# A change to a kernel

A Trainium2 kernel in raw Bass. Each change is traced through the code before it is run; then its result is given, and at the end why.

## The inputs

From the reference program:

~~~python
kernel_name = 'mk_gnn_resnorm_d4_gnn_r32_586bf6'
~~~

The reference program's inputs, by name, type and shape:

~~~text
x: float32 [3125, 128]
src: int32 [53125]
dst: int32 [53125]
edge_attr_128: float32 [53125, 128]
L0_gnn_eps1: float32 []
L0_gnn_w1a: float32 [128, 128]
L0_gnn_b1a: float32 [128]
L0_gnn_g1: float32 [128]
L0_gnn_bt1: float32 [128]
L0_gnn_w1b: float32 [128, 128]
L0_gnn_b1b: float32 [128]
L0_gnn_eps2: float32 []
L0_gnn_w2a: float32 [128, 128]
L0_gnn_b2a: float32 [128]
L0_gnn_g2: float32 [128]
L0_gnn_bt2: float32 [128]
L0_gnn_w2b: float32 [128, 128]
L0_gnn_b2b: float32 [128]
L1_gnn_msg_W1: float32 [384, 128]
L1_gnn_msg_b1: float32 [128]
L1_gnn_msg_W2: float32 [128, 128]
L1_gnn_msg_b2: float32 [128]
L1_gnn_upd_W1: float32 [256, 128]
L1_gnn_upd_b1: float32 [128]
L1_gnn_upd_W2: float32 [128, 128]
L1_gnn_upd_b2: float32 [128]
L1_gnn_ln_gamma: float32 [128]
L1_gnn_ln_beta: float32 [128]
L2_gnn_W1: float32 [3, 256, 256]
L2_gnn_b1: float32 [3, 256]
L2_gnn_gamma: float32 [3, 256]
L2_gnn_beta: float32 [3, 256]
L2_gnn_W2: float32 [3, 128, 256]
L2_gnn_b2: float32 [3, 128]
L3_gnn_W1: float32 [128, 128]
L3_gnn_b1: float32 [128]
L3_gnn_W2: float32 [128, 128]
L3_gnn_b2: float32 [128]
~~~

## The kernel

This version passes the check below. Parts that the changes do not touch are left out, as marked.

~~~python
from contextlib import ExitStack
import concourse.bass as bass
from concourse import mybir
F32 = mybir.dt.float32
I32 = mybir.dt.int32
ALU = mybir.AluOpType
ACT = mybir.ActivationFunctionType
AX = mybir.AxisListType
D = 128
N_NODES = 3125
N_TILES = -(-N_NODES // D)
NP = N_TILES * D
N_EDGES = 53125
GC = 4
GE = GC * D
NG = -(-N_EDGES // GE)
EP = NG * GE
WIN = 64
N_WIN = NP // WIN
UNROLL = 8
E_SLOTS = 4
LAG = 2
EPS = 1e-5
TINY = 1e-30
N_LAYERS2 = 3
WEIGHTS, _at = {}, 0
for _n, _w in ([("w1a", 1), ("w1b", 1), ("w2a", 1), ("w2b", 1), ("msg_xs", 1), ("msg_xd", 1), ("msg_e", 1),
                ("msg_2", 1), ("upd_x", 1), ("upd_a", 1), ("upd_2", 1), ("sage1", 1), ("sage2", 1)]
# ... lines 29 to 32 left out
W_COLS = _at
COLS = ["b1a", "g1", "bt1", "b1b", "b2a", "g2", "bt2", "b2b", "upd_b1", "upd_b2", "sage_b1", "sage_b2"] + [
    f"{k}{l}{h}" for l in range(N_LAYERS2) for k in ("b", "g", "bt") for h in (0, 1)]
ROWS = ["msg_b1", "msg_b2", "ln_g", "ln_b"] + [f"eo_b{l}" for l in range(N_LAYERS2)]
class Count:
    def __init__(self, sem, by=1):
        self.sem, self.by, self.n = sem, by, 0
    def mark(self, ins):
        ins.then_inc(self.sem, self.by)
        self.n += self.by
        return (self.sem, self.n)
    def now(self):
        return (self.sem, self.n)
def wait(eng, *marks):
    for sem, value in marks:
        eng.wait_ge(sem, value)
def hold(eng, *marks):
    for mark in marks:
        wait(eng, mark)
        eng.nop(nofuse=True)
def build(nc, x_n, x_t, e_t, src_g, dst_g, dst_p, dst_row, weights, cols, rows, eps, out, stop_at=None):
    pe, dve, act, pool, sp = nc.tensor, nc.vector, nc.scalar, nc.gpsimd, nc.sync
    with ExitStack() as ctx:
        def sb(name, shape, dt=F32):
            return ctx.enter_context(nc.sbuf_tensor(name, shape, dt))
        def sem(name):
            return ctx.enter_context(nc.semaphore(name))
        def dram(name, shape):
            return nc.dram_tensor(name, shape, F32, kind="Internal").ap()
        w_all = sb("w_all", [D, W_COLS])
        col_all = sb("col_all", [D, len(COLS)])
        row_all = sb("row_all", [D, len(ROWS) * D])
        eps_sb = sb("eps_sb", [D, 2])
        ident = sb("ident", [D, D])
        ones = sb("ones", [D, D])
        eps_c = sb("eps_c", [D, 1])
        node_no = sb("node_no", [D, NP])
# ... lines 70 to 72 left out
        dst_rel = sb("dst_rel", [D, NG * GC])
        w0_i = sb("w0_i", [1, LAG + NG], I32)
        any_wide = sb("any_wide", [1, 1], I32)
        small = sb("small", [D, 64])
        diag = sb("diag", [D, D])
        xT = sb("xT", [D, NP])
        xN = sb("xN", [D, N_TILES, D])
        acc = sb("acc", [D, 2, NP])
        deg = sb("deg", [1, NP])
        tA = sb("tA", [D, NP])
        tN = sb("tN", [D, N_TILES, 2 * D])
        vec = sb("vec", [D, 4 * N_TILES])
        m_half = sb("m_half", [D, UNROLL // 2, GC, 2 * D])
        e_ring = sb("e_ring", [D, E_SLOTS, GE])
        idx_ring = sb("idx_ring", [D, UNROLL, 2, GC], I32)
        oh_ring = sb("oh_ring", [D, 2, GC, WIN])
        oh_wide = sb("oh_wide", [D, GC, WIN])
        sq_ring = sb("sq_ring", [D, 2, GC * 2 * D])
        dst_ring = sb("dst_ring", [WIN, E_SLOTS, GE], I32)
        tabd_ring = sb("tabd_ring", [WIN, E_SLOTS, D])
        ohT_ring = sb("ohT_ring", [WIN, 2, GE])
        win_node = sb("win_node", [WIN, NG])
        win_ring = sb("win_ring", [WIN, 2, 2 * D])
        sums_row = sb("sums_row", [1, 512])
        sgn = sb("sgn", [D, 2 * D])
# ... lines 98 to 100 left out
        banks = ctx.enter_context(nc.psum_tensor("banks", [D, 4, 512], F32))
        acc_ps = ctx.enter_context(nc.psum_tensor("acc_ps", [D, 2, 512], F32))
        st_ps = ctx.enter_context(nc.psum_tensor("st_ps", [D, 512], F32))
        x_ps = ctx.enter_context(nc.psum_tensor("x_ps", [D, 512], F32))
        tab0 = dram("tab0", [NP, D])
        tabs = dram("tabs", [NP, D])
        tabd = dram("tabd", [NP, D])
        tab2 = dram("tab2", [NP, 2 * D])
        pre_dram = dram("pre_dram", [NG, D, GC * 2 * D])
        m_ring = [m_half[:, j, :, :] for j in range(UNROLL // 2)] + [
            tN[:, j * GC:(j + 1) * GC, :] for j in range(UNROLL // 2)]
        v_done, a_done, p_done, g_done = (Count(sem(s)) for s in ("v_done", "a_done", "p_done", "g_done"))
        loaded = Count(sem("loaded"), 16)
        table_w = Count(sem("table_w"), 16)
        out_w = Count(sem("out_w"), 16)
        idx_in = [Count(sem(f"idx_in{j}"), 16) for j in range(UNROLL)]
        e_in = [Count(sem(f"e_in{j}"), 16) for j in range(E_SLOTS)]
        rows_in = [Count(sem(f"rows_in{j}"), 16) for j in range(UNROLL)]
        pre_in = [Count(sem(f"pre_in{j}"), 16) for j in range(UNROLL)]
        pre_out = [Count(sem(f"pre_out{j}"), 16) for j in range(UNROLL)]
        e_relu = Count(sem("e_relu"))
        ve_mm = Count(sem("ve_mm"))
        pre = Count(sem("pre"))
        msg = Count(sem("msg"))
        sq = Count(sem("sq"))
        st_mm = Count(sem("st_mm"))
        sq_add = Count(sem("sq_add"))
        win_out = Count(sem("win_out"))
        win_t = Count(sem("win_t"))
        oh = Count(sem("oh"))
        ohT = Count(sem("ohT"))
        rows_x = [Count(sem(f"rows_x{j}"), 16) for j in range(UNROLL)]
        pre_x = Count(sem("pre_x"))
        sc_mm = Count(sem("sc_mm"))
        sc_add = Count(sem("sc_add"))
        oh_x, mm_x, add_x = (Count(sem(s)) for s in ("oh_x", "mm_x", "add_x"))
        def W(name, a=0, b=None):
            at, width = WEIGHTS[name]
            return w_all[:, at + a:at + (width if b is None else b)]
        def col(name):
            i = COLS.index(name)
            return col_all[:, i:i + 1]
        def row(name):
            i = ROWS.index(name)
            return row_all[:, i * D:(i + 1) * D]
        for q, (c, k) in enumerate(((sc_mm, UNROLL), (st_mm, UNROLL), (sq, UNROLL), (ve_mm, E_SLOTS), (pre, 2), (sc_add, 2),
                                 (sq_add, 2), (ohT, E_SLOTS), (win_out, 2), (win_t, 2))):
            pool.memset(small[:, 16 + q:17 + q], 0.0).then_inc(c.sem, k)
            c.n = k
        g_done.mark(pool.memset(small[:, 0:1], 0.0))
        for dst, src in ((dst_i[:, :], dst_p), (xN[:, :, :], x_n.rearrange("(t p) f -> p t f", p=D)),
                         (row_all[:, :], rows.partition_broadcast(D).rearrange("p a f -> p (a f)")),
                         (eps_sb[:, :], eps.partition_broadcast(D).rearrange("p a f -> p (a f)"))):
            loaded.mark(sp.dma_start(dst, src))
        parts = [(xT[:, :], x_t), (col_all[:, :], cols)] + [
            (w_all[:, k * W_COLS // 6:(k + 1) * W_COLS // 6], weights[:, k * W_COLS // 6:(k + 1) * W_COLS // 6])
            for k in range(6)]
        for q, (dst, src) in zip(pre_out, parts):
            q.mark(act.dma_start(dst, src))
        in_ = (loaded.now(), *[q.now() for q in pre_out])
        wait(pool, g_done.now())
        g_done.mark(pool.iota(node_no_i[:, :], [[1, WIN]], base=0, channel_multiplier=0))
        g_done.mark(pool.iota(node_col_i[:, :], [[1, 1]], base=0, channel_multiplier=1))
        g_done.mark(pool.memset(ones[:, :], 1.0))
        g_done.mark(pool.memset(eps_c[:, :], EPS))
        z = g_done.mark(pool.memset(ident[:, :], 0.0))
        wait(pool, z)
        consts = g_done.mark(pool.affine_select(out=ident[:, :], in_=ident[:, :], compare_op=ALU.not_equal, fill=1.0,
                                                base=0, pattern=[[-1, D]], channel_multiplier=1))
# ... lines 170 to 182 left out
        t = v_done.mark(dve.tensor_tensor(big, big, dst_rel[:, :], ALU.add))
        wait(dve, t)
        gmm = tA[:, 512:512 + 2 * NG]
        v_done.mark(dve.tensor_reduce(gmm[:, 0:NG], big.rearrange("p (g k) -> p g k", k=GC), AX.X, ALU.min))
        t = v_done.mark(dve.tensor_reduce(gmm[:, NG:2 * NG], dst_rel[:, :].rearrange("p (g k) -> p g k", k=GC),
                                          AX.X, ALU.max))
        wait(pe, t, consts)
        for h in range(2):
            t = p_done.mark(pe.transpose(x_ps[0:NG, h * D:(h + 1) * D], gmm[:, h * NG:(h + 1) * NG], ident[:, :]))
        wait(dve, t)
        v_done.mark(dve.tensor_reduce(small[0:NG, 1:2], x_ps[0:NG, 0:D], AX.X, ALU.min))
        t = v_done.mark(dve.tensor_reduce(small[0:NG, 2:3], x_ps[0:NG, D:2 * D], AX.X, ALU.max))
        wait(dve, t)
# ... lines 196 to 204 left out
        part_i = node_col_i[0:WIN, :]
        part_no = v_done.mark(dve.tensor_copy(small[0:WIN, 10:11], part_i))
        t = v_done.mark(dve.tensor_scalar(small[0:NG, 5:6], x_ps[0:NG, 256:257], 0.0, None, ALU.is_equal))
        wait(dve, t)
        t = v_done.mark(dve.tensor_tensor(small[0:NG, 6:7], small[0:NG, 5:6], small[0:NG, 1:2], ALU.mult))
        wait(dve, t)
        t = v_done.mark(dve.tensor_scalar(diag[0:NG, 0:NG], ident[0:NG, 0:NG], small[0:NG, 6:7], None, ALU.mult))
        wait(pe, t)
        t = p_done.mark(pe.matmul(x_ps[:, 0:NG], ones[0:NG, :], diag[0:NG, 0:NG], start=True, stop=True))
        wait(dve, t)
        v_done.mark(dve.memset(w0_i[:, 0:LAG], 0))
        v_done.mark(dve.tensor_copy(w0_i[:, LAG:LAG + NG], x_ps[0:1, 0:NG]))
        wait(dve, part_no)
        v_done.mark(dve.tensor_scalar(small[0:WIN, 9:10], far, 4.0 * NP, small[0:WIN, 10:11], ALU.mult, ALU.add))
        wait(dve, v_done.now())
        v_done.mark(dve.tensor_scalar(win_node[:, :], x_ps[0:WIN, 0:NG], small[0:WIN, 9:10], None, ALU.add))
        d3 = dst_rel[:, :].rearrange("p (g k) -> p g k", k=GC)
        windows = v_done.mark(dve.tensor_tensor(d3, d3, x_ps[:, 0:NG].unsqueeze(2).to_broadcast([D, NG, GC]),
                                                ALU.subtract))
# ... lines 224 to 226 left out
        wide_p = pe.value_load(any_wide[0:1, 0:1], min_val=0, max_val=NG)
        wait(pool, windows)
        wide_g = pool.value_load(any_wide[0:1, 0:1], min_val=0, max_val=NG)
        wait(sp, windows)
        def load_idx(g, j, srcs, done):
            hold(sp, (done.sem, done.n + g - (UNROLL - 1)))
            for k, a in enumerate(srcs):
                sp.dma_start(idx_ring[:, j, k, :], a[bass.ds(g, 1), :, :].rearrange("a p k -> (a p) k")
                             ).then_inc(idx_in[j].sem, 16)
        def gather(i, j, tables, free):
            hold(pool, (idx_in[j].sem, idx_in[j].n + 16 * len(tables) * (i + 1)), *free)
            for k, t in enumerate(tables):
                gather_rows(j, k, t, rows_in)
        def gather_rows(j, k, table_at_width, done):
            table, at, width = table_at_width
            for c in range(GC):
                pool.indirect_dma_start(m_ring[j][:, c, at:at + width], None, table[:, :],
                                        bass.IndirectOffsetOnAxis(ap=idx_ring[:, j, k, c:c + 1], axis=0)
                                        ).then_inc(done[j].sem, 16)
        def rows_ready(i, j, tables=1):
            return (rows_in[j].sem, rows_in[j].n + 16 * GC * tables * (i + 1))
        def e_ready(i, j, loads=1):
            q = e_in[j % E_SLOTS]
            return (q.sem, q.n + 16 * loads * (i * (UNROLL // E_SLOTS) + j // E_SLOTS + 1))
        def load_e(g, j):
            hold(sp, (ve_mm.sem, ve_mm.n + g - (E_SLOTS - 1)))
            sp.dma_start(e_ring[:, j % E_SLOTS, :], e_t[:, bass.ds(g * GE, GE)]).then_inc(e_in[j % E_SLOTS].sem, 16)
        def window_start(g):
            return dve.value_load(w0_i[0:1, bass.ds(g + LAG, 1)], min_val=0, max_val=N_NODES - 1)
        def one_hot(g, j):
            wait(dve, (sc_mm.sem, sc_mm.n + g - 1))
            dve.tensor_tensor(oh_ring[:, j % 2, :, :], node_no[:, 0:WIN].unsqueeze(1).to_broadcast([D, GC, WIN]),
                              dst_rel[:, bass.ds(g * GC, GC)].unsqueeze(2).to_broadcast([D, GC, WIN]),
                              ALU.is_equal).then_inc(oh.sem, 1)
        def wide_mm(g, channels):
            with pe.If(wide_p > 0):
                with pe.Fori(1, N_WIN) as k:
                    at = g * (N_WIN - 1) + k
                    wait(pe, (oh_x.sem, oh_x.n + at))
                    for h, (lhs, m) in enumerate(channels):
                        for c in range(GC):
                            mm = pe.matmul(x_ps[0:m, h * WIN:(h + 1) * WIN], lhs(c), oh_wide[:, c, :],
                                           start=(c == 0), stop=(c == GC - 1))
                    mm.then_inc(mm_x.sem, 1)
        def wide_add(g, sums):
            with dve.If(wide_v > 0):
                with dve.Fori(1, N_WIN) as k:
                    at = g * (N_WIN - 1) + k
                    dve.tensor_tensor(oh_wide[:, :, :],
                                      node_no[:, bass.ds(k * WIN, WIN)].unsqueeze(1).to_broadcast([D, GC, WIN]),
                                      dst_rel[:, bass.ds(g * GC, GC)].unsqueeze(2).to_broadcast([D, GC, WIN]),
                                      ALU.is_equal).then_inc(oh_x.sem, 1)
                    wait(dve, (mm_x.sem, mm_x.n + at))
                    for h, (array, m) in enumerate(sums):
                        a = array[0:m, bass.ds(k * WIN, WIN)]
                        add = dve.tensor_tensor(a, a, x_ps[0:m, h * WIN:(h + 1) * WIN], ALU.add)
                    add.then_inc(add_x.sem, 1)
                    wait(dve, (add_x.sem, add_x.n + at))
        def segment_mm(g, j, ready, channels):
            wait(pe, *ready)
            wide_mm(g, channels)
            wait(pe, (oh.sem, oh.n + g + 1))
            wait(pe, (sc_add.sem, sc_add.n + g - 1))
            for h, (lhs, m) in enumerate(channels):
                for c in range(GC):
                    mm = pe.matmul(acc_ps[0:m, j % 2, h * WIN:(h + 1) * WIN], lhs(c), oh_ring[:, j % 2, c, :],
                                   start=(c == 0), stop=(c == GC - 1))
            mm.then_inc(sc_mm.sem, 1)
        def segment_add(g, w0, product, ps, sums):
            wait(dve, (product.sem, product.n + g + 1))
            wait(dve, (sc_add.sem, sc_add.n + g))
            for h, (array, m) in enumerate(sums):
                a = array[0:m, bass.ds(w0, WIN)]
                add = dve.tensor_tensor(a, a, ps[0:m, h * WIN:(h + 1) * WIN], ALU.add)
            add.then_inc(sc_add.sem, 1)
# ... lines 302 to 315 left out
        def window_out(g, j, halves):
            wait(act, (sc_mm.sem, sc_mm.n + g + 1))
            wait(act, (win_t.sem, win_t.n + g))
            act.copy(win_ring[:, j % 2, 0:halves * D], acc_ps[0:WIN, j % 2, 0:halves * D]).then_inc(win_out.sem, 1)
        def transpose_window(b, slot, halves):
            wait(pe, (win_out.sem, win_out.n + b))
            hold(pe, (sc_add.sem, sc_add.n + b))
            for h in range(halves):
                mm = pe.transpose(window_ps(slot)[:, h * WIN:(h + 1) * WIN],
                                  win_ring[:, slot, h * D:(h + 1) * D], ident[0:WIN, 0:WIN])
            mm.then_inc(win_t.sem, 1)
        def add_window(a, w0, slot, sums):
            wait(dve, (win_t.sem, win_t.n + a))
            wait(dve, (sc_add.sem, sc_add.n + a))
            for h, (array, m) in enumerate(sums):
                to = array[0:m, bass.ds(w0, WIN)]
                add = dve.tensor_tensor(to, to, window_ps(slot)[:, h * WIN:(h + 1) * WIN], ALU.add)
            add.then_inc(sc_add.sem, 1)
        def finish_windows(sums):
            transpose_window(NG, (NG + 1) % 2, len(sums))
            for a in range(NG, NG + LAG):
# ... lines 337 to 341 left out
        def segments_counted():
            for c in (oh, sc_mm, sc_add):
                c.n += NG
            for c in (oh_x, mm_x, add_x):
                c.n += NG * (N_WIN - 1)
        def rings_counted(idx=0, e=0, rows=0, pre_o=0, pre_i=0):
            for qs, k in ((idx_in, idx), (e_in, e), (rows_in, GC * rows), (pre_out, pre_o), (pre_in, pre_i)):
                for q in qs:
                    q.n += 16 * k * NG // len(qs)
        def clear_acc(halves):
            return [v_done.mark(dve.memset(acc[:, h, :], 0.0)) for h in range(halves)]
        def sum_neighbours(table, ready, with_degree=False):
            wait(dve, *clear_acc(1))
            wait(pool, *ready)
            wait(sp, sc_mm.now(), st_mm.now())
            sums = [(acc[:, 0, :], D)] + ([(deg, 1)] if with_degree else [])
            with nc.Fori(0, NG // UNROLL) as i:
                for j in range(UNROLL):
                    g = i * UNROLL + j
                    load_idx(g, j, [src_g], sc_mm)
                    gather(i, j, [(table, 0, D)], [(sc_mm.sem, sc_mm.n + g - (UNROLL - 1))])
                    wide_add(g, sums)
                    one_hot(g, j)
                    if j:
                        segment_add(g - 1, window_start(g - 1), sc_mm, acc_ps[:, (j - 1) % 2, :], sums)
                    chans = [(lambda c, j=j: m_ring[j][:, c, 0:D], D)] + (
                        [(lambda c: ones[:, 0:1], 1)] if with_degree else [])
                    segment_mm(g, j, [rows_ready(i, j)], chans)
                segment_add(g, window_start(g), sc_mm, acc_ps[:, j % 2, :], sums)
            rings_counted(idx=1, rows=1)
            segments_counted()
            return sc_add.now()
        bank_free = [None] * 4
        turn = [0]
        def bank():
            b = turn[0] % 4
            turn[0] += 1
            return b
        def blocks():
            return [(a, min(a + 512, NP)) for a in range(0, NP, 512)]
        def product_T(terms, ready, evacuate):
            wait(pe, *ready)
            marks = []
            for a, b in blocks():
                k = bank()
                if bank_free[k]:
                    wait(pe, bank_free[k])
                for n, (lhs, rhs) in enumerate(terms):
                    mm = pe.matmul(banks[:, k, 0:b - a], lhs, rhs[:, a:b], start=(n == 0), stop=(n == len(terms) - 1))
                done = p_done.mark(mm)
                marks.append((done, k, a, b))
                bank_free[k] = evacuate(banks[:, k, 0:b - a], a, b, done)
                last = bank_free[k]
            return last
        def to_act(out_, func, bias, scale=1.0):
            def evacuate(ps, a, b, done):
                wait(act, done)
                return a_done.mark(act.activation(out_[:, a:b], ps, func, bias=bias, scale=scale))
            return evacuate
        def turn_tiles(src_tile, out_block, ready):
            wait(pe, *ready)
            marks = []
            for t0 in range(0, N_TILES, 4):
                n = min(4, N_TILES - t0)
                k = bank()
                if bank_free[k]:
                    wait(pe, bank_free[k])
                for q in range(n):
                    done = p_done.mark(pe.transpose(banks[:, k, q * D:(q + 1) * D], src_tile(t0 + q), ident[:, :]))
# ... lines 411 to 419 left out
        def N_to_T(src3, out_, ready):
            marks = turn_tiles(lambda t: src3[:, t, :], lambda t0, n: out_[:, t0 * D:(t0 + n) * D], ready)
            wait(dve, *marks)
            return [v_done.mark(dve.memset(out_[:, N_NODES:NP], 0.0))]
        def write_table(src3, table, ready):
            wait(sp, *ready)
            return table_w.mark(sp.dma_start(table.rearrange("(t p) f -> p t f", p=D), src3))
        def node_product(src, rhs, width, ready, bias=None):
# ... lines 428 to 464 left out
        def add_and_norm(yT, ready):
            y3 = tN[:, :, 0:D]
            marks = T_to_N_wide(yT, ready)
            wait(dve, *marks)
            t = v_done.mark(dve.tensor_tensor(xN[:, :, :], xN[:, :, :], y3, ALU.add))
            return norm_N(xN[:, :, :], [t], y3)
        def T_to_N_wide(src, ready):
            wait(pe, *ready)
            marks = []
            for t0 in range(0, N_TILES, 4):
                n = min(4, N_TILES - t0)
                k = bank()
                if bank_free[k]:
                    wait(pe, bank_free[k])
                for q in range(n):
                    done = p_done.mark(pe.transpose(banks[:, k, q * D:(q + 1) * D],
                                                    src[:, (t0 + q) * D:(t0 + q + 1) * D], ident[:, :]))
                eng, cnt = (dve, v_done) if (t0 // 4) % 2 else (act, a_done)
                wait(eng, done)
                o, s = tN[:, t0:t0 + n, 0:D], banks[:, k, 0:n * D].rearrange("p (t f) -> p t f", f=D)
                bank_free[k] = cnt.mark(eng.tensor_copy(o, s) if eng is dve else eng.copy(o, s))
                marks.append(bank_free[k])
            return marks[-2:]
# ... lines 488 to 490 left out
        def gin(layer, inT, wa, ba, g_, bt, wb, bb, func, summed):
            a0 = acc[:, 0, :]
            hid = acc[:, 1, :]
            c = chan
            wait(dve, summed, one)
            t = v_done.mark(dve.scalar_tensor_tensor(out=a0, in0=inT[:, :], scalar=one_eps[:, layer:layer + 1], in1=a0,
                                                     op0=ALU.mult, op1=ALU.add))
            t = product_T([(W(wa), a0)], [t], to_act(hid, ACT.Identity, col(ba)))
            wait(dve, t)
            t = v_done.mark(dve.tensor_reduce(c[:, 0:1], hid[:, 0:N_NODES], AX.X, ALU.add))
            wait(dve, t)
            t = v_done.mark(dve.tensor_scalar(c[:, 1:2], c[:, 0:1], -1.0 / N_NODES, None, ALU.mult))
            wait(act, t)
            t = a_done.mark(act.activation(a0[:, 0:N_NODES], hid[:, 0:N_NODES], ACT.Square, bias=c[:, 1:2],
                                           accum_out=c[:, 2:3]))
            wait(act, t)
            t = a_done.mark(act.activation(c[:, 3:4], c[:, 2:3], ACT.Sqrt, bias=eps_c[:, :], scale=1.0 / N_NODES))
            wait(dve, t)
            t = v_done.mark(dve.reciprocal(c[:, 4:5], c[:, 3:4]))
            wait(dve, t)
            t = v_done.mark(dve.tensor_tensor(c[:, 5:6], c[:, 4:5], col(g_), ALU.mult))
            wait(dve, t)
            t = v_done.mark(dve.scalar_tensor_tensor(out=c[:, 6:7], in0=c[:, 1:2], scalar=c[:, 5:6], in1=col(bt),
                                                     op0=ALU.mult, op1=ALU.add))
            wait(act, t)
            t = a_done.mark(act.activation(a0, hid, ACT.Relu, bias=c[:, 6:7], scale=c[:, 5:6]))
            return product_T([(W(wb), a0)], [t], to_act(tA, func, col(bb)))
        s = sum_neighbours(x_n, list(in_), with_degree=True)
        t = gin(0, xT, "w1a", "b1a", "g1", "bt1", "w1b", "b1b", ACT.Relu, s)
        m = T_to_N_wide(tA, [t])
        t1 = write_table(tN[:, :, 0:D], tab0, m)
        s = sum_neighbours(tab0, [t1])
        t = gin(1, tA, "w2a", "b2a", "g2", "bt2", "w2b", "b2b", ACT.Identity, s)
        xn_ready = add_and_norm(tA, [t])
        xt_ready = N_to_T(xN, xT, [xn_ready])
        def block1(xn_ready, xt_ready):
            m = node_product(xT, W("msg_xs"), D, xt_ready)
            t = write_table(tN[:, :, 0:D], tabs, m)
# ... lines 529 to 534 left out
            t = write_table(tN[:, :, 0:D], tabd, [t])
            wait(dve, *clear_acc(1))
            wait(pool, t)
            start_windows()
            wait(sp, t, sc_mm.now(), st_mm.now())
            def load_window(g, j):
                slot = j % E_SLOTS
# ... lines 542 to 544 left out
                w0 = sp.value_load(w0_i[0:1, bass.ds(g + LAG, 1)], min_val=0, max_val=N_NODES - 1)
                sp.dma_start(tabd_ring[:, slot, :], tabd[bass.ds(w0, WIN), :]).then_inc(e_in[slot].sem, 16)
            def one_hot_T(i, j):
                g = i * UNROLL + j
                wait(dve, e_ready(i, j, loads=3))
                wait(dve, (ve_mm.sem, ve_mm.n + g - 1))
                dve.tensor_tensor(ohT_ring[:, j % 2, :], dst_ring[:, j % E_SLOTS, :],
                                  win_node[:, bass.ds(g, 1)].to_broadcast([WIN, GE]),
                                  ALU.is_equal).then_inc(ohT.sem, 1)
            def edge_product(i, j):
                g = i * UNROLL + j
# ... lines 556 to 625 left out
        def block2(xn_ready, xt_ready):
            hT, h_ready = xT, list(xt_ready)
            for l in range(N_LAYERS2):
# ... lines 629 to 785 left out
                for k in range(4):
                    bank_free[k] = sc_add.now()
                wait(pe, v_done.now(), sc_add.now())
                pe.matmul(x_ps[0:1, 0:D], SH[:, 0:1], W(f"eo_lo{l}"), start=True, stop=False)
                t = p_done.mark(pe.matmul(x_ps[0:1, 0:D], SH[:, 1:2], W(f"eo_hi{l}"), start=False, stop=True))
# ... lines 791 to 797 left out
                hT, h_ready = tA, [t]
                wait(dve, t)
            xn = add_and_norm(tA, h_ready)
            return xn, None
        def block3(xn_ready):
            t = write_table(xN[:, :, :], tab0, [xn_ready])
            for layer, (w, b) in enumerate((("sage1", "sage_b1"), ("sage2", "sage_b2"))):
                s = sum_neighbours(tab0, [t])
                t = product_T([(W(w), acc[:, 0, :])], [s], to_act(tA, ACT.Relu, col(b)))
                if layer == 0:
                    m = T_to_N_wide(tA, [t])
                    t = write_table(tN[:, :, 0:D], tab0, m)
            return add_and_norm(tA, [t])
        stages = [lambda: None]
        if stop_at is None or stop_at > 1:
            xn_ready, xt_ready = block1(xn_ready, xt_ready)
        if stop_at is None or stop_at > 2:
            xn_ready, _ = block2(xn_ready, xt_ready)
        if stop_at is None or stop_at > 3:
            xn_ready = block3(xn_ready)
        wait(sp, xn_ready)
        full = N_NODES // D
        out_w.mark(sp.dma_start(out[0:full * D, :].rearrange("(t p) f -> p t f", p=D), xN[:, 0:full, :]))
        out_w.mark(sp.dma_start(out[full * D:N_NODES, :], xN[0:N_NODES - full * D, full, :]))
        wait(sp, out_w.now(), table_w.now(), *[q.now() for q in pre_out])
WIDE_FROM = WIN
def kernel(**inputs):
    import numpy as np
    import concourse.bacc as bacc
    from concourse.bass_utils import run_bass_kernel_spmd
    a = {k: np.asarray(v) for k, v in inputs.items()}
    def padded(v, shape, fill):
        o = np.full(shape, fill, v.dtype)
        o[tuple(slice(0, n) for n in v.shape)] = v
        return o
    x = padded(a["x"], (NP, D), 0)
    src = padded(a["src"], (EP,), NP - 1).reshape(NG, GC, D)
    dst = padded(a["dst"], (EP,), -1).reshape(NG, GC, D)
    dst_ok = padded(a["dst"], (EP,), NP - 1).reshape(NG, GC, D)
    w = {"w1a": a["L0_gnn_w1a"], "w1b": a["L0_gnn_w1b"], "w2a": a["L0_gnn_w2a"], "w2b": a["L0_gnn_w2b"],
         "msg_xs": a["L1_gnn_msg_W1"][0:D], "msg_xd": a["L1_gnn_msg_W1"][D:2 * D], "msg_e": a["L1_gnn_msg_W1"][2 * D:],
         "msg_2": a["L1_gnn_msg_W2"], "upd_x": a["L1_gnn_upd_W1"][0:D], "upd_a": a["L1_gnn_upd_W1"][D:],
         "upd_2": a["L1_gnn_upd_W2"], "sage1": a["L3_gnn_W1"].T, "sage2": a["L3_gnn_W2"].T}
    c = {"b1a": a["L0_gnn_b1a"], "g1": a["L0_gnn_g1"], "bt1": a["L0_gnn_bt1"], "b1b": a["L0_gnn_b1b"],
         "b2a": a["L0_gnn_b2a"], "g2": a["L0_gnn_g2"], "bt2": a["L0_gnn_bt2"], "b2b": a["L0_gnn_b2b"],
         "upd_b1": a["L1_gnn_upd_b1"], "upd_b2": a["L1_gnn_upd_b2"], "sage_b1": a["L3_gnn_b1"], "sage_b2": a["L3_gnn_b2"]}
    r = {"msg_b1": a["L1_gnn_msg_b1"], "msg_b2": a["L1_gnn_msg_b2"], "ln_g": a["L1_gnn_ln_gamma"],
         "ln_b": a["L1_gnn_ln_beta"]}
    for l in range(N_LAYERS2):
        w1, w2 = a["L2_gnn_W1"][l].T, a["L2_gnn_W2"][l].T
        w |= {f"eh{l}": w1[0:D], f"ee{l}": w1[D:], f"eo_lo{l}": w2[0:D], f"eo_hi{l}": w2[D:]}
        for h in range(2):
            part = slice(h * D, (h + 1) * D)
            c |= {f"b{l}{h}": a["L2_gnn_b1"][l][part], f"g{l}{h}": a["L2_gnn_gamma"][l][part],
                  f"bt{l}{h}": a["L2_gnn_beta"][l][part]}
        r[f"eo_b{l}"] = a["L2_gnn_b2"][l]
    arrays = {
        "x_n": x, "x_t": x.T, "e_t": padded(a["edge_attr_128"], (EP, D), 0).T,
        "src_g": src.transpose(0, 2, 1), "dst_g": dst_ok.transpose(0, 2, 1),
        "dst_p": dst.reshape(NG * GC, D).T, "dst_row": dst.reshape(NG, GE),
        "weights": np.concatenate([w[k] for k in WEIGHTS], axis=1),
        "cols": np.stack([c[k] for k in COLS], axis=1), "rows": np.stack([r[k] for k in ROWS]),
        "eps": np.stack([a["L0_gnn_eps1"], a["L0_gnn_eps2"]]).reshape(1, 2),
    }
    arrays = {k: np.ascontiguousarray(v) for k, v in arrays.items()}
    nc = bacc.Bacc("TRN2", target_bir_lowering=False, num_devices=1)
    args = [nc.dram_tensor(k, v.shape, mybir.dt.from_np(v.dtype), kind="ExternalInput").ap() for k, v in arrays.items()]
    o = nc.dram_tensor("out", (N_NODES, D), F32, kind="ExternalOutput").ap()
    build(nc, *args, o)
    return run_bass_kernel_spmd(nc, [arrays], core_ids=[0]).results[0]["out"]
~~~

## The check

Each version is built for the chip and then run in the instruction-level simulator with its race detector on. The run must end, and the outputs must be finite and agree with the reference within bounds. A version can fail by a data race, a semaphore race, a deadlock, NaN or inf, wrong values, a read of memory that it has not written, or a refusal by the build. The simulator fills memory that was never written with NaN and refuses most reads of bytes that still belong to an earlier tile. The race detector takes semaphore waits and drains, with what follows from them, as order. Queue order serves between TensorE's matmuls and transposes, except in the row-tile case below; on another engine it does not order a compute instruction's write after an earlier compute instruction's read, whatever the distance. It also counts as data races, when nothing orders them, two engines on one PSUM bank and 32-partition quadrant, reads included; two matmuls from different row tiles of one tiling mode into one bank and quadrant; and two Pool instructions in which different Q7 cores both read or both write the same 16 partitions, the cores being counted from each operand's start partition. A wait on an engine's compute instruction covers its earlier compute instructions. Most reads of SBUF or PSUM bytes last written under another tensor's name are refused, padding included.

## Change 1, to the kernel above

~~~diff
--- before.py
+++ after.py
@@ -3,6 +3,8 @@
 from concourse import mybir
 F32 = mybir.dt.float32
 I32 = mybir.dt.int32
+BF16 = mybir.dt.bfloat16
+FP16 = mybir.dt.float16
 ALU = mybir.AluOpType
 ACT = mybir.ActivationFunctionType
 AX = mybir.AxisListType
@@ -19,6 +21,9 @@
 N_WIN = NP // WIN
 UNROLL = 8
 E_SLOTS = 4
+ADJ_WIN = 40
+ADJ_BLOCK = 320
+MAX_COUNT = 256
 LAG = 2
 EPS = 1e-5
 TINY = 1e-30
@@ -50,15 +55,15 @@
     for mark in marks:
         wait(eng, mark)
         eng.nop(nofuse=True)
-def build(nc, x_n, x_t, e_t, src_g, dst_g, dst_p, dst_row, weights, cols, rows, eps, out, stop_at=None):
+def build(nc, x_n, x_t, e_t, src_g, dst_g, dst_p, dst_row, src_p, weights, cols, rows, eps, out, stop_at=None):
     pe, dve, act, pool, sp = nc.tensor, nc.vector, nc.scalar, nc.gpsimd, nc.sync
     with ExitStack() as ctx:
         def sb(name, shape, dt=F32):
             return ctx.enter_context(nc.sbuf_tensor(name, shape, dt))
         def sem(name):
             return ctx.enter_context(nc.semaphore(name))
-        def dram(name, shape):
-            return nc.dram_tensor(name, shape, F32, kind="Internal").ap()
+        def dram(name, shape, dt=F32):
+            return nc.dram_tensor(name, shape, dt, kind="Internal").ap()
         w_all = sb("w_all", [D, W_COLS])
         col_all = sb("col_all", [D, len(COLS)])
         row_all = sb("row_all", [D, len(ROWS) * D])
@@ -88,6 +93,16 @@
         oh_ring = sb("oh_ring", [D, 2, GC, WIN])
         oh_wide = sb("oh_wide", [D, GC, WIN])
         sq_ring = sb("sq_ring", [D, 2, GC * 2 * D])
+        key = sb("key", [D, NG * GC])
+        lane = sb("lane", [D, NG * GC])
+        adj_at = sb("adj_at", [D, NG])
+        adj_at_i = sb("adj_at_i", [1, NG], I32)
+        carry_i = sb("carry_i", [1, NG], I32)
+        irregular = sb("irregular", [1, 1], I32)
+        key_no = sb("key_no", [D, ADJ_WIN * N_TILES], FP16)
+        ident_bf = sb("ident_bf", [D, D], BF16)
+        lane_ring = sb("lane_ring", [D, 2, GC, D], BF16)
+        adj_ring = sb("adj_ring", [D, 2, ADJ_WIN * N_TILES], BF16)
         dst_ring = sb("dst_ring", [WIN, E_SLOTS, GE], I32)
         tabd_ring = sb("tabd_ring", [WIN, E_SLOTS, D])
         ohT_ring = sb("ohT_ring", [WIN, 2, GE])
@@ -107,6 +122,16 @@
         tabd = dram("tabd", [NP, D])
         tab2 = dram("tab2", [NP, 2 * D])
         pre_dram = dram("pre_dram", [NG, D, GC * 2 * D])
+        adj = dram("adj", [D, NP, N_TILES], BF16)
+        def as_bf16(tile, size):
+            return tile.bitcast(BF16)[:, 0:size]
+        key_ring = [as_bf16(r, GC * ADJ_WIN * N_TILES).rearrange("p (c k) -> p c k", c=GC)
+                    for r in (e_ring.rearrange("p s e -> p (s e)"), sq_ring.rearrange("p s e -> p (s e)"))]
+        adj_in = [as_bf16(r, ADJ_BLOCK * N_TILES).rearrange("p (d t) -> p d t", t=N_TILES)
+                  for r in (m_half.rearrange("p j c f -> p (j c f)"), tN.rearrange("p t f -> p (t f)"))]
+        parts = [as_bf16(acc[:, 1, 0:NP // 2], NP), as_bf16(acc[:, 1, NP // 2:NP], NP),
+                 as_bf16(e_ring.rearrange("p s e -> p (s e)"), NP)]
+        parts = [r.rearrange("p (t f) -> p t f", f=D) for r in parts]
         m_ring = [m_half[:, j, :, :] for j in range(UNROLL // 2)] + [
             tN[:, j * GC:(j + 1) * GC, :] for j in range(UNROLL // 2)]
         v_done, a_done, p_done, g_done = (Count(sem(s)) for s in ("v_done", "a_done", "p_done", "g_done"))
@@ -116,6 +141,7 @@
         idx_in = [Count(sem(f"idx_in{j}"), 16) for j in range(UNROLL)]
         e_in = [Count(sem(f"e_in{j}"), 16) for j in range(E_SLOTS)]
         rows_in = [Count(sem(f"rows_in{j}"), 16) for j in range(UNROLL)]
+        rows_again = [Count(sem(f"rows_again{j}"), 16) for j in range(UNROLL)]
         pre_in = [Count(sem(f"pre_in{j}"), 16) for j in range(UNROLL)]
         pre_out = [Count(sem(f"pre_out{j}"), 16) for j in range(UNROLL)]
         e_relu = Count(sem("e_relu"))
@@ -130,6 +156,13 @@
         oh = Count(sem("oh"))
         ohT = Count(sem("ohT"))
         rows_x = [Count(sem(f"rows_x{j}"), 16) for j in range(UNROLL)]
+        key_oh = Count(sem("key_oh"))
+        adj_mm = Count(sem("adj_mm"))
+        adj_cp = Count(sem("adj_cp"))
+        adj_st = Count(sem("adj_st"), 16)
+        block_in = [Count(sem(f"block_in{k}"), 16) for k in range(2)]
+        block_mm = Count(sem("block_mm"))
+        block_out = Count(sem("block_out"))
         pre_x = Count(sem("pre_x"))
         sc_mm = Count(sem("sc_mm"))
         sc_add = Count(sem("sc_add"))
@@ -144,7 +177,7 @@
             i = ROWS.index(name)
             return row_all[:, i * D:(i + 1) * D]
         for q, (c, k) in enumerate(((sc_mm, UNROLL), (st_mm, UNROLL), (sq, UNROLL), (ve_mm, E_SLOTS), (pre, 2), (sc_add, 2),
-                                 (sq_add, 2), (ohT, E_SLOTS), (win_out, 2), (win_t, 2))):
+                                 (sq_add, 2), (ohT, E_SLOTS), (adj_mm, 2), (adj_cp, 2), (block_mm, 2), (block_out, 2), (win_out, 2), (win_t, 2))):
             pool.memset(small[:, 16 + q:17 + q], 0.0).then_inc(c.sem, k)
             c.n = k
         g_done.mark(pool.memset(small[:, 0:1], 0.0))
@@ -152,11 +185,13 @@
                          (row_all[:, :], rows.partition_broadcast(D).rearrange("p a f -> p (a f)")),
                          (eps_sb[:, :], eps.partition_broadcast(D).rearrange("p a f -> p (a f)"))):
             loaded.mark(sp.dma_start(dst, src))
-        parts = [(xT[:, :], x_t), (col_all[:, :], cols)] + [
+        src_i = tA[:, 1024:1024 + NG * GC].bitcast(I32)
+        ins = [(xT[:, :], x_t), (col_all[:, :], cols)] + [
             (w_all[:, k * W_COLS // 6:(k + 1) * W_COLS // 6], weights[:, k * W_COLS // 6:(k + 1) * W_COLS // 6])
             for k in range(6)]
-        for q, (dst, src) in zip(pre_out, parts):
+        for q, (dst, src) in zip(pre_out, ins):
             q.mark(act.dma_start(dst, src))
+        loaded.mark(sp.dma_start(src_i, src_p))
         in_ = (loaded.now(), *[q.now() for q in pre_out])
         wait(pool, g_done.now())
         g_done.mark(pool.iota(node_no_i[:, :], [[1, WIN]], base=0, channel_multiplier=0))
@@ -186,6 +221,9 @@
         v_done.mark(dve.tensor_reduce(gmm[:, 0:NG], big.rearrange("p (g k) -> p g k", k=GC), AX.X, ALU.min))
         t = v_done.mark(dve.tensor_reduce(gmm[:, NG:2 * NG], dst_rel[:, :].rearrange("p (g k) -> p g k", k=GC),
                                           AX.X, ALU.max))
+        top_diag = tA[0:NG, 3072:3072 + NG]
+        carry_f = tA[0:1, 2048 - NG:2048]
+        lane_f = tA[:, 1440:1440 + NG * GC]
         wait(pe, t, consts)
         for h in range(2):
             t = p_done.mark(pe.transpose(x_ps[0:NG, h * D:(h + 1) * D], gmm[:, h * NG:(h + 1) * NG], ident[:, :]))
@@ -208,12 +246,59 @@
         wait(dve, t)
         t = v_done.mark(dve.tensor_tensor(small[0:NG, 6:7], small[0:NG, 5:6], small[0:NG, 1:2], ALU.mult))
         wait(dve, t)
-        t = v_done.mark(dve.tensor_scalar(diag[0:NG, 0:NG], ident[0:NG, 0:NG], small[0:NG, 6:7], None, ALU.mult))
+        v_done.mark(dve.tensor_scalar(diag[0:NG, 0:NG], ident[0:NG, 0:NG], small[0:NG, 6:7], None, ALU.mult))
+        t = v_done.mark(dve.tensor_scalar(top_diag, ident[0:NG, 0:NG], small[0:NG, 2:3], None, ALU.mult))
         wait(pe, t)
-        t = p_done.mark(pe.matmul(x_ps[:, 0:NG], ones[0:NG, :], diag[0:NG, 0:NG], start=True, stop=True))
+        pe.matmul(x_ps[:, 0:NG], ones[0:NG, :], diag[0:NG, 0:NG], start=True, stop=True)
+        t = p_done.mark(pe.matmul(x_ps[:, 128:128 + NG], ones[0:NG, :], top_diag, start=True, stop=True))
         wait(dve, t)
         v_done.mark(dve.memset(w0_i[:, 0:LAG], 0))
         v_done.mark(dve.tensor_copy(w0_i[:, LAG:LAG + NG], x_ps[0:1, 0:NG]))
+        wait(dve, v_done.now())
+        v_done.mark(dve.tensor_copy(adj_at[:, :], x_ps[:, 0:NG]))
+        top = tA[:, 512:512 + NG]
+        v_done.mark(dve.tensor_copy(top, x_ps[:, 128:128 + NG]))
+        wait(dve, v_done.now())
+        t = v_done.mark(dve.memset(adj_at[:, 0:1], 0.0))
+        wait(dve, t)
+        v_done.mark(dve.tensor_copy(adj_at_i[:, :], adj_at[0:1, :]))
+        a_, flags = adj_at[0:1, :], tA[0:1, 2048:2048 + 4 * NG]
+        step, span, over, end = (flags[:, k * NG:(k + 1) * NG] for k in range(4))
+        v_done.mark(dve.memset(flags, 0.0))
+        wait(dve, v_done.now())
+        v_done.mark(dve.tensor_tensor(step[:, 1:NG], a_[:, 1:NG], a_[:, 0:NG - 1], ALU.subtract))
+        v_done.mark(dve.tensor_tensor(span, top[0:1, :], a_, ALU.subtract))
+        v_done.mark(dve.tensor_tensor(over[:, 1:NG], top[0:1, 0:NG - 1], a_[:, 1:NG], ALU.subtract))
+        v_done.mark(dve.tensor_scalar(end[:, 0:1], a_[:, NG - 1:NG], float(NP - D - ADJ_WIN), None, ALU.is_lt))
+        wait(dve, v_done.now())
+        t = v_done.mark(dve.tensor_scalar(carry_f, step, 0.0, float(ADJ_WIN - 1), ALU.max, ALU.min))
+        wait(dve, t)
+        v_done.mark(dve.tensor_scalar(carry_i[:, :], carry_f, float(N_TILES), None, ALU.mult))
+        v_done.mark(dve.tensor_scalar(step, step, float(ADJ_WIN), None, ALU.is_ge))
+        v_done.mark(dve.tensor_scalar(span, span, float(ADJ_WIN), None, ALU.is_ge))
+        v_done.mark(dve.tensor_scalar(over, over, 0.0, None, ALU.is_gt))
+        wait(dve, v_done.now())
+        v_done.mark(dve.tensor_reduce(small[0:1, 12:13], flags, AX.X, ALU.add))
+        lane_i, tile_i = tA[:, 2560:2560 + NG * GC].bitcast(I32), src_i
+        v_done.mark(dve.tensor_scalar(lane_i, src_i, D - 1, None, ALU.bitwise_and))
+        wait(dve, v_done.now())
+        v_done.mark(dve.tensor_copy(lane[:, :], lane_i))
+        v_done.mark(dve.tensor_scalar(tile_i, src_i, D.bit_length() - 1, None, ALU.arith_shift_right))
+        k3 = key[:, :].rearrange("p (g k) -> p g k", k=GC)
+        v_done.mark(dve.tensor_tensor(k3, dst_rel[:, :].rearrange("p (g k) -> p g k", k=GC),
+                                      adj_at[:, :].unsqueeze(2).to_broadcast([D, NG, GC]), ALU.subtract))
+        wait(dve, v_done.now())
+        v_done.mark(dve.tensor_copy(lane_f, tile_i))
+        wait(dve, v_done.now())
+        v_done.mark(dve.scalar_tensor_tensor(out=key[:, :], in0=key[:, :], scalar=float(N_TILES), in1=lane_f,
+                                             op0=ALU.mult, op1=ALU.add))
+        v_done.mark(dve.tensor_copy(key_no[:, :], node_no[:, 0:ADJ_WIN * N_TILES]))
+        v_done.mark(dve.tensor_copy(ident_bf[:, :], ident[:, :]))
+        v_done.mark(dve.memset(adj_ring[:, 1, :], 0.0))
+        wait(dve, v_done.now())
+        v_done.mark(dve.memset(adj_in[1][:, 0:D, :], 0.0))
+        wait(act, v_done.now())
+        adj_st.mark(act.dma_start(adj[:, NP - D:NP, :], adj_in[1][:, 0:D, :]))
         wait(dve, part_no)
         v_done.mark(dve.tensor_scalar(small[0:WIN, 9:10], far, 4.0 * NP, small[0:WIN, 10:11], ALU.mult, ALU.add))
         wait(dve, v_done.now())
@@ -233,18 +318,19 @@
             for k, a in enumerate(srcs):
                 sp.dma_start(idx_ring[:, j, k, :], a[bass.ds(g, 1), :, :].rearrange("a p k -> (a p) k")
                              ).then_inc(idx_in[j].sem, 16)
-        def gather(i, j, tables, free):
+        def gather(i, j, tables, free, done=None):
             hold(pool, (idx_in[j].sem, idx_in[j].n + 16 * len(tables) * (i + 1)), *free)
             for k, t in enumerate(tables):
-                gather_rows(j, k, t, rows_in)
+                gather_rows(j, k, t, done or rows_in)
         def gather_rows(j, k, table_at_width, done):
             table, at, width = table_at_width
             for c in range(GC):
                 pool.indirect_dma_start(m_ring[j][:, c, at:at + width], None, table[:, :],
                                         bass.IndirectOffsetOnAxis(ap=idx_ring[:, j, k, c:c + 1], axis=0)
                                         ).then_inc(done[j].sem, 16)
-        def rows_ready(i, j, tables=1):
-            return (rows_in[j].sem, rows_in[j].n + 16 * GC * tables * (i + 1))
+        def rows_ready(i, j, rows=None):
+            q = (rows or rows_in)[j]
+            return (q.sem, q.n + 16 * GC * (i + 1))
         def e_ready(i, j, loads=1):
             q = e_in[j % E_SLOTS]
             return (q.sem, q.n + 16 * loads * (i * (UNROLL // E_SLOTS) + j // E_SLOTS + 1))
@@ -350,27 +436,119 @@
                     q.n += 16 * k * NG // len(qs)
         def clear_acc(halves):
             return [v_done.mark(dve.memset(acc[:, h, :], 0.0)) for h in range(halves)]
-        def sum_neighbours(table, ready, with_degree=False):
+        def adj_one_hots(g, j):
+            wait(dve, (adj_mm.sem, adj_mm.n + g - 1))
+            dve.tensor_tensor(lane_ring[:, j % 2, :, :], node_no[:, 0:D].unsqueeze(1).to_broadcast([D, GC, D]),
+                              lane[:, bass.ds(g * GC, GC)].unsqueeze(2).to_broadcast([D, GC, D]), ALU.is_equal)
+            for c in range(GC):
+                last = dve.tensor_scalar(key_ring[j % 2][:, c, :], key_no[:, :], key[:, bass.ds(g * GC + c, 1)], None,
+                                         ALU.is_equal)
+            last.then_inc(key_oh.sem, 1)
+        def adj_product(g, j):
+            at = pe.value_load(carry_i[0:1, bass.ds(g, 1)], min_val=0, max_val=(ADJ_WIN - 1) * N_TILES)
+            wait(pe, (key_oh.sem, key_oh.n + g + 1))
+            hold(pe, (adj_cp.sem, adj_cp.n + g))
+            half = ADJ_WIN // 2 * N_TILES
+            for h in range(2):
+                for c in range(GC):
+                    mm = pe.matmul(banks[:, 2 * (j % 2) + h, 0:half], lane_ring[:, j % 2, c, :],
+                                   key_ring[j % 2][:, c, h * half:(h + 1) * half],
+                                   start=(c == 0), stop=(h == 1 and c == GC - 1), skip_group_check=True)
+            pe.matmul(banks[:, 2 * (j % 2), 0:N_TILES], ident_bf[:, :], adj_ring[:, (j + 1) % 2, bass.ds(at, N_TILES)],
+                      start=False, stop=True, skip_group_check=True).then_inc(adj_mm.sem, 1)
+        def adj_store(g, j):
+            wait(act, (adj_mm.sem, adj_mm.n + g + 1))
+            half = ADJ_WIN // 2 * N_TILES
+            act.copy(adj_ring[:, j % 2, :].rearrange("p (h k) -> p h k", h=2),
+                     banks[:, 2 * (j % 2):2 * (j % 2) + 2, 0:half]).then_inc(adj_cp.sem, 1)
+            first = act.value_load(adj_at_i[0:1, bass.ds(g, 1)], min_val=0, max_val=N_NODES - 1)
+            hold(act, (adj_st.sem, adj_st.n + 16 * g))
+            hold(act, (adj_cp.sem, adj_cp.n + g + 1))
+            act.dma_start(adj[:, bass.ds(first, ADJ_WIN), :].rearrange("p d t -> p (d t)"), adj_ring[:, j % 2, :]
+                          ).then_inc(adj_st.sem, 16)
+        def sum_neighbours(table, ready, rows, first=False):
             wait(dve, *clear_acc(1))
             wait(pool, *ready)
             wait(sp, sc_mm.now(), st_mm.now())
-            sums = [(acc[:, 0, :], D)] + ([(deg, 1)] if with_degree else [])
+            sums = [(acc[:, 0, :], D)] + ([(deg, 1)] if first else [])
             with nc.Fori(0, NG // UNROLL) as i:
                 for j in range(UNROLL):
                     g = i * UNROLL + j
                     load_idx(g, j, [src_g], sc_mm)
-                    gather(i, j, [(table, 0, D)], [(sc_mm.sem, sc_mm.n + g - (UNROLL - 1))])
+                    gather(i, j, [(table, 0, D)], [(sc_mm.sem, sc_mm.n + g - (UNROLL - 1))], rows)
+                    if first:
+                        adj_one_hots(g, j)
+                        adj_product(g, j)
+                        adj_store(g, j)
                     wide_add(g, sums)
                     one_hot(g, j)
                     if j:
                         segment_add(g - 1, window_start(g - 1), sc_mm, acc_ps[:, (j - 1) % 2, :], sums)
                     chans = [(lambda c, j=j: m_ring[j][:, c, 0:D], D)] + (
-                        [(lambda c: ones[:, 0:1], 1)] if with_degree else [])
-                    segment_mm(g, j, [rows_ready(i, j)], chans)
+                        [(lambda c: ones[:, 0:1], 1)] if first else [])
+                    segment_mm(g, j, [rows_ready(i, j, rows)], chans)
                 segment_add(g, window_start(g), sc_mm, acc_ps[:, j % 2, :], sums)
-            rings_counted(idx=1, rows=1)
+            rings_counted(idx=1)
+            for q in rows:
+                q.n += 16 * GC * NG // UNROLL
             segments_counted()
+            if first:
+                for c in (key_oh, adj_mm, adj_cp):
+                    c.n += NG
+                adj_st.n += 16 * NG
             return sc_add.now()
+        def bf16_parts(src3, ready):
+            rest = acc[:, 0, :].rearrange("p (t f) -> p t f", f=D)
+            wait(dve, *ready)
+            t = v_done.mark(dve.tensor_copy(parts[0], src3))
+            wait(dve, t)
+            t = v_done.mark(dve.tensor_tensor(rest, src3, parts[0], ALU.subtract))
+            wait(dve, t)
+            t = v_done.mark(dve.tensor_copy(parts[1], rest))
+            wait(dve, t)
+            t = v_done.mark(dve.tensor_tensor(rest, rest, parts[1], ALU.subtract))
+            wait(dve, t)
+            return v_done.mark(dve.tensor_copy(parts[2], rest))
+        def adjacency_product(ready):
+            wait(sp, *ready)
+            wait(pe, *ready)
+            wait(act, *ready)
+            blocks_ = NP // ADJ_BLOCK
+            with nc.Fori(0, blocks_ // 2) as i:
+                for k in range(2):
+                    b = i * 2 + k
+                    hold(sp, (block_mm.sem, block_mm.n + b - 1))
+                    sp.dma_start(adj_in[k].rearrange("p d t -> p (d t)"),
+                                 adj[:, bass.ds(b * ADJ_BLOCK, ADJ_BLOCK), :].rearrange("p d t -> p (d t)")
+                                 ).then_inc(block_in[k].sem, 16)
+                    wait(pe, (block_in[k].sem, block_in[k].n + 16 * (i + 1)))
+                    wait(pe, (block_out.sem, block_out.n + b - 1))
+                    for n, (t, part) in enumerate((t, part) for t in range(N_TILES) for part in parts):
+                        mm = pe.matmul(banks[:, k, 0:ADJ_BLOCK], part[:, t, :], adj_in[k][:, :, t],
+                                       start=(n == 0), stop=(n == 3 * N_TILES - 1))
+                    mm.then_inc(block_mm.sem, 1)
+                    hold(act, (block_mm.sem, block_mm.n + b + 1))
+                    act.copy(acc[:, 0, bass.ds(b * ADJ_BLOCK, ADJ_BLOCK)], banks[:, k, 0:ADJ_BLOCK]
+                             ).then_inc(block_out.sem, 1)
+            for q in (block_mm, block_out):
+                q.n += blocks_
+            for q in block_in:
+                q.n += 16 * blocks_ // 2
+        def sum_neighbours_again(src3, table, ready, stored):
+            t = bf16_parts(src3, ready)
+            at_ease = [t, stored] + [m for m in bank_free if m]
+            with nc.If(gather_again > 0):
+                sum_neighbours(table, at_ease, rows_again)
+                wait(dve, sc_add.now())
+            with nc.Else():
+                adjacency_product(at_ease)
+                wait(dve, block_out.now())
+                for n, (q, k) in enumerate([(sc_mm, NG), (sc_add, NG), (oh, NG)] + [(q, 16 * NG // UNROLL) for q in idx_in]):
+                    dve.memset(small[:, 32 + n:33 + n], 0.0).then_inc(q.sem, k)
+            t = v_done.mark(dve.memset(small[:, 14:15], 0.0))
+            for k in range(4):
+                bank_free[k] = t
+            return t
         bank_free = [None] * 4
         turn = [0]
         def bank():
@@ -515,11 +693,25 @@
             wait(act, t)
             t = a_done.mark(act.activation(a0, hid, ACT.Relu, bias=c[:, 6:7], scale=c[:, 5:6]))
             return product_T([(W(wb), a0)], [t], to_act(tA, func, col(bb)))
-        s = sum_neighbours(x_n, list(in_), with_degree=True)
+        s = sum_neighbours(x_n, [*in_, adj_st.now()], rows_in, first=True)
+        wait(dve, s)
+        v_done.mark(dve.tensor_reduce(small[0:1, 13:14], deg[:, :], AX.X, ALU.max))
+        wait(dve, v_done.now())
+        t = v_done.mark(dve.tensor_scalar(small[0:1, 13:14], small[0:1, 13:14], float(MAX_COUNT), small[0:1, 12:13],
+                                          ALU.is_gt, ALU.add))
+        wait(dve, t)
+        t = v_done.mark(dve.tensor_copy(irregular[:, :], small[0:1, 13:14]))
+        for eng in (pe, dve, act, pool, sp):
+            wait(eng, t)
+            eng.nop(nofuse=True)
+        gather_again = nc.values_load(irregular[0:1, 0:1], min_val=0, max_val=4 * NG + 1)
+        for k in range(4):
+            bank_free[k] = adj_cp.now()
+        wait(sp, adj_st.now())
         t = gin(0, xT, "w1a", "b1a", "g1", "bt1", "w1b", "b1b", ACT.Relu, s)
         m = T_to_N_wide(tA, [t])
         t1 = write_table(tN[:, :, 0:D], tab0, m)
-        s = sum_neighbours(tab0, [t1])
+        s = sum_neighbours_again(tN[:, :, 0:D], tab0, m, t1)
         t = gin(1, tA, "w2a", "b2a", "g2", "bt2", "w2b", "b2b", ACT.Identity, s)
         xn_ready = add_and_norm(tA, [t])
         xt_ready = N_to_T(xN, xT, [xn_ready])
@@ -801,12 +993,14 @@
             return xn, None
         def block3(xn_ready):
             t = write_table(xN[:, :, :], tab0, [xn_ready])
+            src3, m = xN[:, :, :], [xn_ready]
             for layer, (w, b) in enumerate((("sage1", "sage_b1"), ("sage2", "sage_b2"))):
-                s = sum_neighbours(tab0, [t])
+                s = sum_neighbours_again(src3, tab0, m, t)
                 t = product_T([(W(w), acc[:, 0, :])], [s], to_act(tA, ACT.Relu, col(b)))
                 if layer == 0:
                     m = T_to_N_wide(tA, [t])
                     t = write_table(tN[:, :, 0:D], tab0, m)
+                    src3 = tN[:, :, 0:D]
             return add_and_norm(tA, [t])
         stages = [lambda: None]
         if stop_at is None or stop_at > 1:
@@ -819,7 +1013,7 @@
         full = N_NODES // D
         out_w.mark(sp.dma_start(out[0:full * D, :].rearrange("(t p) f -> p t f", p=D), xN[:, 0:full, :]))
         out_w.mark(sp.dma_start(out[full * D:N_NODES, :], xN[0:N_NODES - full * D, full, :]))
-        wait(sp, out_w.now(), table_w.now(), *[q.now() for q in pre_out])
+        wait(sp, out_w.now(), table_w.now(), adj_st.now(), *[q.now() for q in pre_out])
 WIDE_FROM = WIN
 def kernel(**inputs):
     import numpy as np
@@ -855,6 +1049,7 @@
         "x_n": x, "x_t": x.T, "e_t": padded(a["edge_attr_128"], (EP, D), 0).T,
         "src_g": src.transpose(0, 2, 1), "dst_g": dst_ok.transpose(0, 2, 1),
         "dst_p": dst.reshape(NG * GC, D).T, "dst_row": dst.reshape(NG, GE),
+        "src_p": src.reshape(NG * GC, D).T,
         "weights": np.concatenate([w[k] for k in WEIGHTS], axis=1),
         "cols": np.stack([c[k] for k in COLS], axis=1), "rows": np.stack([r[k] for k in ROWS]),
         "eps": np.stack([a["L0_gnn_eps1"], a["L0_gnn_eps2"]]).reshape(1, 2),
~~~

### Trace

1. The diff, in order.
- Constants: BF16, FP16, `ADJ_WIN` 40, `ADJ_BLOCK` 320, `MAX_COUNT` 256.
- `build` gains `src_p`; `dram` gains a dtype.
- New SBUF: `key`, `lane`, `adj_at`, `adj_at_i`, `carry_i`, `irregular`, `key_no`, `ident_bf`, `lane_ring`, `adj_ring`.
- New DRAM `adj`. Views `key_ring` (on `e_ring`, `sq_ring`), `adj_in` (on `m_half`, `tN`), `parts` (on `acc[:, 1]`, `e_ring`).
- New semaphores `rows_again`, `key_oh`, `adj_mm`, `adj_cp`, `adj_st`, `block_in`, `block_mm`, `block_out`; four more credit memsets.
- The load list is renamed `ins`; `src_i` is loaded into `tA[:, 1024:1440]`.
- Setup: a second matmul into `x_ps[:, 128:232]`, flags, carry offsets, keys, and zeros stored to the end of `adj`.
- `gather` and `rows_ready` take a semaphore list.
- `sum_neighbours` builds the adjacency when `first`; `bf16_parts`, `adjacency_product` and `sum_neighbours_again` are new.
- Main: the `irregular` flag, `values_load`, `bank_free`; the later sums go through `sum_neighbours_again`; host adds `src_p`.

2. Sizes. `N_TILES` = 25, `NP` = 3200, `NG` = 104. `key_ring` needs 4 x 1000 x 2 = 8000 bytes of 8192. `adj_in[0]` needs 16000 of 16384, `parts[2]` 6400 of 8192. New SBUF is about 12.9 KB per partition; the total cannot be formed because some allocations are left out. `small` now holds credits in columns 16 to 29 and uses 32 to 42 later, within 64.

3. Setup values. Is `x_ps[:, 0:NG]` lost by the second matmul with `start=True`? The Trainium skill's page "PSUM — Partial Sum Buffer" says only bits are cleared, not data, and the columns 128 to 231 are disjoint. The data stays. `step`, `span`, `over`, `end` are zeroed, waited on, written, waited on, then thresholded; `carry_f` is computed before `step` is overwritten. `tile_i` overwrites `src_i` only after the `bitwise_and` has been waited on. The DVE wait that covers the `src_i` load lies in left-out setup lines, so nothing is concluded from it.

4. Does `key` match padding edges? Their dst is -1, so key is at most (-1 - a) * 25 + 24, which is negative. `key_no` runs 0 to 999, exact in fp16. No match.

5. Zero store and gather. `adj_in[1]` lies over `tN`, which gathers of j = 4..7 write. The first sum's pool wait includes `adj_st.now()` = 16, so the DMA has finished reading. The first window store holds `adj_st` at 16 too, so the two DRAM writes are ordered.

6. Adjacency loop, credits 2. At g = 0 the one-hots wait `adj_mm` >= 1. At g = 2 they wait for 3, meaning product 0 is finished; slot 0 is free. The product holds `adj_cp` >= 2 + g, so copy g-1 is done: the carry source `adj_ring[(j+1)%2]` is written. At g = 0 it is the zeroed slot 1, covered by `key_oh` from the same DVE. At g = 103 it waits 105, which copy 102 supplies.

7. Does copy g overwrite a slot that store g-2 is still reading? The copy comes before `hold(act, (adj_st.sem, adj_st.n + 16 * g))`. Step g-1 already held 16 + 16(g-1), which includes store g-2. It closes.

8. Accumulation. The h = 0 group opens in bank 2*(j%2), h = 1 opens in the next bank, and the carry matmul adds into the first with `start=False`. The second opening clears another bank. Each half is 500 columns, inside one bank. Operands are all bf16. It closes.

9. Coverage of `adj`. Starts step by under 40 when no flag is set, the last start is at least 3032, so windows reach 3072, where the zeros begin. `over` rejects any overlap beyond the shared first destination. For sorted edges with 17 per node on average, 512 edges span about 31 destinations and the last group starts near 3102, so the flag is 0 and `Else` runs.

10. `adjacency_product`. Ten blocks of 320. The load of b = 2 holds `block_mm` >= 3, after block 0. PE waits `block_out` >= 3 at b = 2, so bank 0 has been copied. `ready` contains the parts mark and `stored`, so `tN` is free. At b = 9 the copy waits 12, which the last product gives. It closes.

11. Counter bookkeeping over the two arms. The question is whether every counter advanced in Python by one arm is also advanced by the other. The `If` arm calls `sum_neighbours`, whose first line is `wait(dve, *clear_acc(1))`. `clear_acc` does `v_done.mark(dve.memset(acc[:, h, :], 0.0))`: Python adds 1 to `v_done.n`, but the increment instruction lies inside the `If` arm.

12. The `Else` arm supplies `sc_mm`, `sc_add`, `oh` (104 each) and `idx_in` (16 * 13 = 208 each). `adjacency_product` increments only `block_in`, `block_mm`, `block_out`. `v_done` has no increment there.

13. With numbers: let `v_done` be V after `bf16_parts`, in hardware and Python. Tracing the `If` arm puts Python at V+1. With `Else` taken hardware remains V. The following `t = v_done.mark(dve.memset(small[:, 14:15], 0.0))` returns V+2, while hardware reaches V+1.

14. Can anything fill the missing one? The result goes to `gin(1, ...)`, which begins `wait(dve, summed, one)` with `summed` = (v_done, V+2). All `v_done` marks are DVE instructions, and DVE itself is stopped at this wait. No other engine increments that semaphore. DVE never proceeds; PE, ACT and SP then wait on its later marks.

15. Other `If`-arm counts: `rows_again` is waited on only in the gather arm; `oh_x`, `mm_x`, `add_x` matter only when wide, which also sets the gather flag. These are harmless.

16. Weighing. The missing `v_done` increment is certain on every schedule once the product arm is taken, and the edge layout that the 40-wide windows are built for takes it at the first `sum_neighbours_again`. The first loop traced clean. The remaining doubt is the input's regularity and the left-out setup waits. The forecast is a hang, DVE waiting on its own semaphore.

Verdict before the run: it deadlocks (chance of passing: 11 in 100).

### Result

The version deadlocked.

~~~text
DeadlockException: Deadlock detected!
simulate(): machine quiescent with 17 timeline(s) still parked — deadlock:
  core 0 I-3663: parked on SemWait { wait: SyncWait { sync_type: semaphore, id: 100, ant_name: Some("v_done"), wait_mode: sem_ge_imm, wait_value: Some(118), wait_reg: None }, receive_overhead_ns: 11 }
  core 0 I-3666: parked on SemWait { wait: SyncWait { sync_type: semaphore, id: 100, ant_name: Some("v_done"), wait_mode: sem_ge_imm, wait_value: Some(119), wait_reg: None }, receive_overhead_ns: 12 }
  core 0 I-3669: parked on SemWait { wait: SyncWait { sync_type: semaphore, id: 102, ant_name: Some("p_done"), wait_mode: sem_ge_imm, wait_value: Some(44), wait_reg: None }, receive_overhead_ns: 8 }
[cut]
~~~

## Trying a fix

Steps 11 to 14 found it. With V = 116, I-3663's 118 is step 13's V+2, against 117 reached. I-3666's 119 fits the next DVE mark, I-3669's 44 a product behind it; the message is cut. `Else` must supply one `v_done` increment per call.

~~~diff
--- before.py
+++ after.py
@@ -544,4 +544,5 @@
                 adjacency_product(at_ease)
                 wait(dve, block_out.now())
+                dve.memset(adj_at[:, 0:1], 0.0).then_inc(v_done.sem, 1)
                 for n, (q, k) in enumerate([(sc_mm, NG), (sc_add, NG), (oh, NG)] + [(q, 16 * NG // UNROLL) for q in idx_in]):
                     dve.memset(small[:, 32 + n:33 + n], 0.0).then_inc(q.sem, k)
~~~

Each arm now adds 1 to `v_done`, so hardware reaches 118 and all three calls stay level. The memset writes `adj_at`, whose last read is in setup, so it adds no buffer and no live overlap. `block_mm`, `block_out` and `block_in` recount correctly over the calls. The remaining risk is a race or wrong value beyond the first product, where the failed run never arrived and lines are left out. Chance of passing: 80 in 100.

The patched version passed the check.

The run confirms that the missing increment was the only thing that stopped this input; the patched version was not run on a chip. It took `Else`, because the added line lies in that arm alone and could not otherwise have changed the result; the `If` arm's count rests on the code. The patch cures the fault and adds only one DVE memset per product. Another place is to take the clear out of `sum_neighbours` and issue it before each call: for the later sums, after `bf16_parts` and a DVE wait on its mark, and before `nc.If`, with the clear's mark in `at_ease`. That form was not run.

## Why change 1 failed

The deciding rule comes from the code: a semaphore rises only by executed increments, while `Count.mark` adds to Python's count as each arm is built. A counter with a later wait that runs whichever arm was taken therefore needs, in each arm, as many executed increments as Python's count gained over the whole branch. Before the change `sum_neighbours` ran unconditionally, so its clear was always executed. A chip taking `Else` would hang too (not run).

The trace in hindsight. The forecast was right, and steps 11 to 14 decided it with the right cause and arithmetic. Step 14 is false in "PE, ACT and SP then wait on its later marks": in `gin`, ACT first waits on `done`, a `p_done` mark from PE, through `wait(act, done)`. Step 3 errs in a detail: `end` is compared with `ALU.is_lt` as it is written, and is not thresholded afterwards. Step 9's claim that the flag is 0 assumed sorted, even edges; the deadlock supports that `Else` ran, since that arm alone left `v_done` short. The setup wait left open in step 3 lies in left-out lines; the patched version passed with them unchanged, so no fault showed there. No second fault appeared.

To carry over. When straight-line code with build-time semaphore counters is moved into one arm of a runtime `If`, list every counter marked in that arm, helpers included, and check that the other arm executes the same increments, counted only once in Python, or that nothing outside waits on them except code that runs only if this arm ran.
